# Causal multi-head attention followed by a gated product-key feed-forward layer

A Trainium2 kernel in raw Bass, and a series of changes to it. Each change is traced through the code, then its result is given.

The first block projects the tokens. For each batch `b` and half `u` it splits queries and keys into three bf16 parts in `qs`, a ring of `QS` = 4 slots indexed by `n = 2 * b + u` modulo `QS`, and, except for the last batch, whose stores come in the second block, stores them to `q_scr` and `k_scr`. The second block walks 16 groups of four heads: `load_parts` fetches operands, the tensor engine follows `GROUP_ORDER` (x for max chunks, s for scores, p for products), the vector engine reduces the maxima and the scalar engine does the exponentials. The third block normalises the attention output and runs the feed-forward part. Explicit semaphore counts order most of the work across engines and DMAs; some semaphores start with a credit such as `FREE`, `ONE` or `PV_START`.

## The inputs

The reference program's inputs, by name, type and shape:

~~~text
L0_attn_x: float32 [4, 1024, 128]
L0_attn_W_qkv: float32 [384, 128]
L0_attn_b_qkv: float32 [384]
L0_attn_W_o: float32 [128, 128]
L0_attn_b_o: float32 [128]
L0_ffn_Wg: float32 [128, 512]
L0_ffn_bg: float32 [512]
L0_ffn_Wu: float32 [128, 512]
L0_ffn_bu: float32 [512]
L0_ffn_Wd: float32 [512, 128]
L0_ffn_bd: float32 [128]
L0_ffn_Wq: float32 [128, 512]
L0_ffn_keys: float32 [4, 64, 2, 64]
L0_ffn_down_embed: float32 [512, 128]
L0_ffn_up_embed: float32 [512, 128]
~~~

## The kernel

This version passes the check below. Parts that the changes do not touch are left out, as marked.

~~~python
from contextlib import ExitStack
import concourse.bass as bass
from concourse import mybir
F32 = mybir.dt.float32
BF16 = mybir.dt.bfloat16
U32 = mybir.dt.uint32
ALU = mybir.AluOpType
ACT = mybir.ActivationFunctionType
AX = mybir.AxisListType
P = 128
BATCH, SEQ, D = 4, 1024, 128
HEADS, DH = 16, 8
TOKENS = BATCH * SEQ
TILES = TOKENS // P
CHUNK = 512
CHUNKS = TOKENS // CHUNK
TPC = CHUNK // P
HG = 4
GH = HEADS // HG
GROUPS = BATCH * HG
PARTS = 3
SPLIT_ROWS = PARTS * PARTS * DH
M_ROW = SPLIT_ROWS
VW = DH + 1
F = 512
FC = F // P
NEXP = 512
NK = 64
RH = 4
KPH = 8
XIN = NEXP // NK
EPS = 1e-5
SM_SCALE = float(DH) ** -0.5
BIG = 3.0e38
MARKED = 2.9e38
FAR = 1.0e38
UNITS = []
# ... lines 38 to 45 left out
NU = len(UNITS)
PIECES = [(_k, _a) for _k in range(NU) for _a in range(2)]
PPG = len(PIECES)
HALF_PIECES = sum(2 for _half, _at, _w in UNITS if _half == 0)
DIAG_UNITS = [k for k, (h, at, w) in enumerate(UNITS) if at[0][0] >= 4 * h]
SPG = NU * GH
MPG = len(DIAG_UNITS) * GH
MAXC = []
for _i in range(SEQ // P - 1, -1, -1):
    _end = P * (_i + 1)
    for _part, (_c0, _c1) in enumerate([(0, CHUNK), (CHUNK, _end)] if _end > CHUNK else [(0, _end)]):
        for _hh in range(GH):
            MAXC.append((_i, _part, _hh, _c0, _c1))
CPG = len(MAXC)
AHEAD = 18
GROUP_ORDER = "xpxxpxsxxsxxsxxsxppxxsxsxxpxxxsspxxsxsxppxxsxxsxxxxxsspxsxxsxpxxsxsxpxssxxxpsxsxxsxs"
CARRIED = 4
COPY_AT = (12, 4)
X_SLOTS = 3
VG_AT = 41
FREE = 2
QS = 4
LOADS = 6
ONE = 1
S_BANK, O_BANK, X_BANK = 0, 4, 5
PV_START = 4
M_STEPS = 6
NCAND = 2 * KPH + 2 * (KPH - 2)
PE_ORDER = ("out3-1 hid1+1 sim3+1 sum+2 mix0 exp0+1 hid2+1 hid3+1 exp1+1 exp2+1 mix1 out0 out1 mix2 exp3+1 "
             "turn+2 mix3 sim0+2 out2 sim1+2 hid0+2 sim2+2").split()
ACT_ORDER = ("g0+1 cs2+1 sq-1 g1+1 e4 sp+2 e5 cs3+1 d0+1 g2+1 g3+1 d1+1 x0+1 e6 l0+1 e7 d2+1 d3+1 xt+2 e0+1 "
              "e1+1 cs0+2 x1+1 e2+1 l1+1 cs1+2 e3+1").split()
DVE_ORDER = ("w1-1 m6-1 nb0 m7-1 norm+1 w2-1 cand1 t1 w3-1 m0 m1 den1 m2 top0+1 m3 h0+1 nb1 h1+1 top1+1 m4 "
              "cand0+1 m5 top2+1 w0 h2+1 h3+1 fin-1 t0+1 top3+1 den0+1").split()
POOL_ORDER = ("s1 s2 add1-1 low0 rstd+1 add2-1 add3-1 low1 s3 weigh+2 s0+1 add0 pow-1").split()
FIRST_ROUND, LAST_ROUND = -2, CHUNKS
def step_of(word):
    name = word.rstrip("+-0123456789")
    rest = word[len(name):]
    at = next((i for i, ch in enumerate(rest) if ch in "+-"), len(rest))
    return name, int(rest[:at]) if at else None, int(rest[at:]) if at < len(rest) else 0
def rounds(order):
    for c in range(FIRST_ROUND, LAST_ROUND + 1):
# ... lines 89 to 92 left out
RING_ITEMS = []
# ... lines 94 to 100 left out
RING_AT = {item: n for n, item in enumerate(RING_ITEMS)}
RING = 3
def by_act(n):
    return sum(item[0] != "up" for item in RING_ITEMS[:n + 1])
def by_dve(n):
    return sum(item[0] == "up" for item in RING_ITEMS[:n + 1])
def wait_alone(eng, signal, value, done):
    if not isinstance(value, int):
        value = eng.to_reg(value)
    eng.wait_ge(done, 1)
    eng.wait_ge(signal, value)
def build(nc, x, W_qkv, b_qkv, W_o, b_o, Wg, bg, Wu, bu, Wd, bd, Wq, keys, down, up, out):
    q_scr = nc.dram_tensor("q_scr", [GROUPS, GH, 5, DH, SEQ], BF16).ap()
    k_scr = nc.dram_tensor("k_scr", [GROUPS, GH, PARTS, DH, SEQ], BF16).ap()
    m_scr = nc.dram_tensor("m_scr", [GROUPS, P, PARTS * 32], BF16).ap()
    o_scr = nc.dram_tensor("o_scr", [GROUPS, P, SEQ], F32).ap()
    r_scr = nc.dram_tensor("r_scr", [BATCH, P, P], F32).ap()
    with ExitStack() as ctx:
        def sb(name, shape, dt=F32):
            return ctx.enter_context(nc.sbuf_tensor(name, shape, dt))
        def sem(name):
            return ctx.enter_context(nc.semaphore(name))
        ps = ctx.enter_context(nc.psum_tensor("ps", [P, 8, 512], F32))
# ... lines 124 to 148 left out
        xT_ready = sem("xT_ready")
        xT_read = sem("xT_read")
        qk_ready = sem("qk_ready")
        v_ready = sem("v_ready")
        q_read = sem("q_read")
        v_read = sem("v_read")
        r_made = sem("r_made")
        p2_made = sem("p2_made")
        p3_made = sem("p3_made")
        qk_stored = [sem(f"qk_stored{u}") for u in range(QS)]
        p3_stored = [sem(f"p3_stored{u}") for u in range(QS)]
        pads_made = sem("pads_made")
        xop_loaded = [sem(f"xop_loaded{u}") for u in range(2)]
        sop_loaded = [sem(f"sop_loaded{u}") for u in range(2)]
        mrow_loaded = [sem(f"mrow_loaded{u}") for u in range(2)]
        mx_ready = sem("mx_ready")
        mx_read = sem("mx_read")
        m_chain = sem("m_chain")
        m_stored = sem("m_stored")
        v_staged = sem("v_staged")
# ... lines 169 to 212 left out
        out_stored = [sem(f"out_stored{u}") for u in range(2)]
        x_chunks = x.rearrange("b (h t p) d -> (b h) p t d", h=SEQ // CHUNK, p=P)
        out_chunks = out.rearrange("b (h t p) d -> (b h) p t d", h=SEQ // CHUNK, p=P)
        xbT = sb("xbT", [P, CHUNKS, CHUNK])
        dn = sb("dn", [P, BATCH, P])
        attO = sb("attO", [P, 2, CHUNK])
        rcpB = sb("rcpB", [P, 2, CHUNK])
        Os = sb("Os", [P, 2, CHUNK])
        def load_dens(eng, b):
            for g in range(HG):
                src = o_scr[b * HG + g].rearrange("(h r) t -> h r t", r=32)[:, DH, :].rearrange("h (k t) -> h k t", t=P)
                eng.dma_start(dn[32 * g:32 * g + 32, b, :], src).then_inc(dn_loaded, 16)
        def load_att(eng, c):
            b, u = divmod(c, 2)
            rows = o_scr[b * HG:(b + 1) * HG].rearrange("g (h r) t -> (g h) r t", r=32)
            eng.dma_start(attO[:, u, :], rows[:, 0:DH, CHUNK * u:CHUNK * (u + 1)]).then_inc(att_loaded[u], 16)
            each = r_scr[b].rearrange("(h k) t -> h (k t)", k=SEQ // P)[:, CHUNK * u:CHUNK * (u + 1)]
            eng.dma_start(rcpB[:, u, :], each.unsqueeze(1).broadcast_to([HEADS, DH, CHUNK])).then_inc(att_loaded[u], 16)
        operands = ctx.enter_context(ExitStack())
        vaug = operands.enter_context(nc.sbuf_tensor("vaug", [P, GROUPS, SEQ // P, GH, VW], F32))
        qs = operands.enter_context(nc.sbuf_tensor("qs", [P, QS, 2, PARTS, CHUNK], BF16))
        Qx, Kx, Qa, Ka = [operands.enter_context(nc.sbuf_tensor(name, [P, 2, GH, SEQ], BF16))
                          for name in ("Qx", "Kx", "Qa", "Ka")]
        def q_part(b, u, s):
            return q_scr[bass.ds(b * HG, HG), :, s, :, CHUNK * u:CHUNK * (u + 1)].rearrange("n h d t -> (n h) d t")
        def k_part(b, u, s):
            return k_scr[bass.ds(b * HG, HG), :, s, :, CHUNK * u:CHUNK * (u + 1)].rearrange("n h d t -> (n h) d t")
        def load_parts(eng, qdst, kdst, g, done):
            rows = PARTS * DH
            for r in range(PARTS):
                src = q_scr[g, :, r:r + PARTS, :, :].rearrange("n h s d t -> (n s d) h t")
                eng.dma_start(qdst[rows * r:rows * (r + 1), :, :], src).then_inc(done, 16)
                eng.dma_start(kdst[rows * r:rows * (r + 1), :, :],
                              k_scr[g].rearrange("n h s d t -> (n s d) h t")).then_inc(done, 16)
        STORES = 6
        def store_parts(sp, b):
            for u in range(2):
                sp.wait_ge(p2_made, 4 * b + 2 * u + 2)
                slot = (2 * b + u) % QS
                for s in (0, 1, 3, 4):
                    sp.dma_start(q_part(b, u, s), qs[:, slot, 0, s % PARTS, :]).then_inc(qk_stored[slot], 16)
                for s in (0, 1):
                    sp.dma_start(k_part(b, u, s), qs[:, slot, 1, s, :]).then_inc(qk_stored[slot], 16)
        with ExitStack() as phase:
            def sa(name, shape, dt=F32):
                return phase.enter_context(nc.sbuf_tensor(name, shape, dt))
            wqkv_nat = sa("wqkv_nat", [P, 3, P])
            wo_nat = sa("wo_nat", [P, P])
            down_nat = sa("down_nat", [P, FC, D])
            wq_nat = sa("wq_nat", [P, F])
            kbdT = sa("kbdT", [P, 4, P])
            WqT = sa("WqT", [P, 4, P])
# ... lines 265 to 269 left out
            with nc.Block() as block:
                @block.sync
                def _(sp):
                    for signal in (s_ready, *o_stored, o_read):
                        sp.sem_inc(signal, ONE)
                    sp.dma_start(down_nat[:], down.rearrange("(c p) d -> p c d", p=P)).then_inc(prep_loaded, 16)
                    sp.dma_start(wq_nat[:], Wq).then_inc(prep_loaded, 16)
                    sp.dma_start(wo_nat[:], W_o).then_inc(prep_loaded, 16)
                    sp.wait_ge(kbd_zeroed, 1)
                    for p in range(2):
                        for h in range(RH):
                            hl = h % 2
                            sp.dma_start(kbdT[64 * hl:64 * hl + 64, 2 * p + h // 2, 64 * hl:64 * hl + 64],
                                         keys[h, :, p, :]).then_inc(prep_loaded, 16)
                    sp.dma_start(Wg_sb[:], Wg).then_inc(wts_loaded, 16)
                    sp.dma_start(Wu_sb[:], Wu).then_inc(wts_loaded, 16)
                    sp.dma_start(Wd_sb[:], Wd.rearrange("(c p) d -> p c d", p=P)).then_inc(wts_loaded, 16)
                    sp.dma_start(up_sb[:], up.rearrange("(c p) d -> p c d", p=P)).then_inc(wts_loaded, 16)
                    for i, bias in enumerate((bg, bu)):
                        sp.dma_start(bgu[:, i, :], bias.rearrange("(c p) -> p c", p=P),
                                     allow_slow_non_contiguous=True).then_inc(wts_loaded, 16)
                    sp.dma_start(bd_col[:], bd.rearrange("(p o) -> p o", o=1),
                                 allow_slow_non_contiguous=True).then_inc(wts_loaded, 16)
                    for b in range(BATCH - 1):
                        store_parts(sp, b)
                    for u in range(2):
                        sp.wait_ge(qk_stored[u], STORES * 16)
                        sp.wait_ge(p3_stored[u], 32)
                    sp.wait_ge(pads_made, 2)
                    load_parts(sp, Qx[:, 0], Kx[:, 0], bass.ds(0, 1), xop_loaded[0])
                    sp.wait_ge(wts_loaded, 16 * 7)
                @block.gpsimd
                def _(pool):
                    pool.memset(ident[:], 0.0).then_inc(consts_made, 1)
                    pool.wait_ge(consts_made, 1)
                    pool.affine_select(out=ident[:], in_=ident[:], compare_op=ALU.not_equal, fill=1.0, base=0,
                                       pattern=[[1, P]], channel_multiplier=-1).then_inc(consts_made, 1)
                    pool.memset(kbdT[:], 0.0).then_inc(kbd_zeroed, 1)
                    pool.memset(vaug[:], 1.0).then_inc(consts_made, 1)
                    pool.memset(mhalf[:], -0.5)
                    pool.wait_ge(consts_made, 2)
                    pool.tensor_scalar(center[:], ident[:], -1.0 / D, None, ALU.add).then_inc(consts_made, 1)
                    pool.memset(Kx[:], 0.0).then_inc(pads_made, 1)
                    for b in range(BATCH):
                        for u in range(2):
                            n = 2 * b + u
                            if b > 1:
                                pool.wait_ge(p3_stored[n % QS], 32)
                            for w in range(2):
                                pool.wait_ge(p2_made, 2 * n + w + 1)
                                pool.tensor_tensor(qs[:, n % QS, w, 2, :], rf[:, u, w, :], qs[:, n % QS, w, 1, :],
                                                   ALU.subtract).then_inc(p3_made, 1)
                            if b < BATCH - 1:
                                pool.wait_ge(p3_made, 2 * n + 2)
                                pool.dma_start(q_part(b, u, 2), qs[:, n % QS, 0, 2, :]).then_inc(
                                    p3_stored[n % QS], 16)
                                pool.dma_start(k_part(b, u, 2), qs[:, n % QS, 1, 2, :]).then_inc(
                                    p3_stored[n % QS], 16)
                @block.scalar
                def _(act):
                    act.dma_start(wqkv_nat[:], W_qkv.rearrange("(c p) d -> p c d", p=P)).then_inc(wqkv_loaded, 16)
                    bqkv = b_qkv.rearrange("(w p) -> p w", w=3)
                    act.dma_start(bqk[:], bqkv[:, 0:2], allow_slow_non_contiguous=True).then_inc(wqkv_loaded, 16)
                    act.dma_start(bo_col[:], b_o.rearrange("(p o) -> p o", o=1),
                                  allow_slow_non_contiguous=True).then_inc(wqkv_loaded, 16)
                    act.dma_start(bv_row[:], b_qkv.rearrange("(w d) -> w d", w=3)[2:3, :].broadcast_to([P, D])).then_inc(wqkv_loaded, 16)
                    for u in range(2):
                        act.dma_start(xin[:, u, :, :], x_chunks[u]).then_inc(x_loaded[u], 16)
                    def turned_weights(n, bank, dst):
                        act.wait_ge(wT_ready, n)
                        src = ps[:, bank, 0:dst.free_size()]
                        if len(dst.shape) == 3:
                            src = src.rearrange("p (a b) -> p a b", b=P)
                        act.activation(dst, src, ACT.Copy).then_inc(wT_read, 1)
                    turned_weights(1, 0, WqkvT[:, :, :])
                    act.wait_ge(wqkv_loaded, 64)
                    act.sem_inc(q_read, 2 * FREE)
                    for b in range(BATCH):
                        for u in range(2):
                            n = 2 * b + u
                            if b < BATCH - 1:
                                act.wait_ge(xT_ready, n + 1)
                                act.dma_start(xin[:, u, :, :], x_chunks[n + 2]).then_inc(x_loaded[u], 16)
                            act.wait_ge(xT_read, n + 1 + FREE)
                            act.activation(xbT[:, n, :], xT[:, u, :], ACT.Identity, bias=bo_col[:, 0:1]).then_inc(xb_made, 1)
                            if b > 1:
                                act.wait_ge(qk_stored[n % QS], STORES * 16)
                            for w in range(2):
                                act.wait_ge(qk_ready, 2 * n + w + 1)
                                if b > 0:
                                    act.wait_ge(r_made, 2 * (n - 2) + w + 1)
                                act.activation(qf[:, u, w, :], ps[:, 2 + 2 * w + u, :], ACT.Identity,
                                               bias=bqk[:, w:w + 1])
                                act.activation(qs[:, n % QS, w, 0, :], ps[:, 2 + 2 * w + u, :], ACT.Identity,
                                               bias=bqk[:, w:w + 1]).then_inc(q_read, 1)
                    for n, (bank, dst) in enumerate(((1, WoC[:, :]), (2, downT[:, :]), (3, WqT[:, :, :]),
                                                     (4, kbd[:, :, :]), (5, Wsim[:, :, :]))):
                        turned_weights(n + 2, bank, dst)
# ... lines 368 to 419 left out
                def _(dve):
                    dve.sem_inc(xT_read, FREE)
                    dve.sem_inc(v_read, FREE)
                    dve.memset(Qx[:], 0.0).then_inc(pads_made, 1)
                    dve.wait_ge(consts_made, 3)
                    dve.wait_ge(wqkv_loaded, 64)
                    def copy_turned(b, u):
                        n = 2 * b + u
                        dve.wait_ge(xT_ready, n + 1)
                        if b > 0:
                            dve.wait_ge(v_ready, n - 1)
                            dve.wait_ge(xb_made, n - 1)
                        dve.tensor_copy(xT[:, u, :], ps[:, u, :]).then_inc(xT_read, 1)
                    def split(b, u):
                        n = 2 * b + u
                        for w in range(2):
                            dve.wait_ge(q_read, 2 * n + w + 1 + 2 * FREE)
                            if b > 0:
                                dve.wait_ge(p3_made, 2 * (n - 2) + w + 1)
                            dve.tensor_tensor(rf[:, u, w, :], qf[:, u, w, :], qs[:, n % QS, w, 0, :],
                                              ALU.subtract).then_inc(r_made, 1)
                            dve.wait_ge(r_made, 2 * n + w + 1)
                            dve.tensor_copy(qs[:, n % QS, w, 1, :], rf[:, u, w, :]).then_inc(p2_made, 1)
                        dve.wait_ge(v_ready, n + 1)
                        for t in range(TPC):
                            dst = vaug[:, b * HG:(b + 1) * HG, TPC * u + t, :, 0:DH]
                            last = dve.tensor_tensor(dst, ps[:, 6 + u, P * t:P * (t + 1)].rearrange(
                                "p (g h d) -> p g h d", g=HG, d=DH), bv_row[:].rearrange(
                                "p (g h d) -> p g h d", g=HG, d=DH), ALU.add)
                        last.then_inc(v_read, 1)
                    copy_turned(0, 0)
                    copy_turned(0, 1)
                    for b in range(BATCH - 1):
                        for u in range(2):
                            split(b, u)
                            copy_turned(b + 1, u)
                    split(BATCH - 1, 0)
                    split(BATCH - 1, 1)
        with ExitStack() as phase:
            def sa(name, shape, dt=F32):
                return phase.enter_context(nc.sbuf_tensor(name, shape, dt))
            probs = sa("probs", [P, 2, GH, 2 * CHUNK])
            Vg = sa("Vg", [P, 2, SEQ // P, GH, VW])
            tri = sa("tri", [P, CHUNK])
            junk = sa("junk", [P, 4, CHUNK], BF16)
            mx = sa("mx", [P, GH, SEQ // P, 2])
            mm_ = sa("rowmax", [P, 32])
            mr = sa("mr", [P, 32])
            msp = sa("msp", [P, PARTS * 32], BF16)
            mT = sa("mT", [P, PARTS * 32], BF16)
            with nc.Block() as block:
                @block.sync
                def _(sp):
                    def m_rows(g, u, reg):
                        sp.wait_ge(m_chain, M_STEPS * (g + 1))
                        sp.dma_start(m_scr[reg].rearrange("n p c -> (n p) c"), mT[:]).then_inc(m_stored, 16)
                        sp.wait_ge(m_stored, 16 * (g + 1))
                        src = m_scr[reg].rearrange("n (b c) (s r) -> b (n s) c r", b=4, s=PARTS)
                        for blk in range(4):
                            dst = Qa[M_ROW:M_ROW + PARTS, u, :, :].rearrange(
                                "s h (i b r) -> s b (h i) r", b=4, r=32)[:, blk]
                            sp.dma_start(dst, src[blk]).then_inc(mrow_loaded[u], 16)
                    load_parts(sp, Qx[:, 1], Kx[:, 1], bass.ds(1, 1), xop_loaded[1])
                    store_parts(sp, BATCH - 1)
                    for u in range(2):
                        sp.wait_ge(p3_made, 4 * (BATCH - 1) + 2 * u + 2)
                        sp.dma_start(q_part(BATCH - 1, u, 2), qs[:, (2 * BATCH - 2 + u) % QS, 0, 2, :]).then_inc(
                            qk_stored[(2 * BATCH - 2 + u) % QS], 16)
                        sp.dma_start(k_part(BATCH - 1, u, 2), qs[:, (2 * BATCH - 2 + u) % QS, 1, 2, :]).then_inc(
                            qk_stored[(2 * BATCH - 2 + u) % QS], 16)
                    sp.wait_ge(pads_made, 5)
                    load_parts(sp, Qa[:, 0], Ka[:, 0], bass.ds(0, 1), sop_loaded[0])
                    for u in range(2):
                        for slot, stores in ((u, 2 * STORES), (u + 2, 2 * STORES + 2)):
                            sp.wait_ge(qk_stored[slot], 16 * stores)
                        sp.wait_ge(p3_stored[u], 64)
                        sp.wait_ge(p3_stored[u + 2], 32)
                    m_rows(0, 0, bass.ds(0, 1))
                    def store_o(n, half):
                        sp.wait_ge(o_read, 2 * n + half + 1 + ONE)
                        sp.dma_start(o_scr[bass.ds(n, 1), :, CHUNK * half:CHUNK * (half + 1)].rearrange(
                            "n p t -> (n p) t"), Os[:, half, :]).then_inc(o_stored[half], 16)
                    def load_next_max(n, u):
                        sp.wait_ge(mx_read, CPG * (n - 1))
                        load_parts(sp, Qx[:, u], Kx[:, u], bass.ds(n, 1), xop_loaded[u])
                    def group(n, u, ahead):
                        sp.wait_ge(s_ready, SPG * n + ONE)
                        load_parts(sp, Qa[:, 1 - u], Ka[:, 1 - u], bass.ds(n + 1, 1), sop_loaded[1 - u])
                        store_o(n, 0)
                        if ahead:
                            load_next_max(n + 3, 1 - u)
                        m_rows(n + 1, 1 - u, bass.ds(n + 1, 1))
                        store_o(n, 1)
                    load_next_max(2, 0)
                    with sp.Fori(0, GROUPS // 2 - 2) as i:
                        for u in range(2):
                            group(2 * i + u, u, True)
                    group(GROUPS - 4, 0, True)
                    group(GROUPS - 3, 1, False)
                    group(GROUPS - 2, 0, False)
                    for half in range(2):
                        sp.wait_ge(o_stored[half], 16 * HG * (BATCH - 1) + ONE)
                    for b in range(BATCH - 1):
                        load_dens(sp, b)
                    store_o(GROUPS - 1, 0)
                    sp.wait_ge(rcp_made, 1)
                    sp.dma_start(r_scr[0:BATCH - 1].rearrange("b p t -> p b t"),
                                 dn[:, 0:BATCH - 1, :]).then_inc(rcp_stored, 16)
                    sp.wait_ge(rcp_stored, 16)
                    for c in range(2):
                        load_att(sp, c)
                    store_o(GROUPS - 1, 1)
                @block.gpsimd
                def _(pool):
                    pool.memset(tri[:], 0.0).then_inc(consts_made, 1)
                    pool.wait_ge(consts_made, 5)
                    pool.affine_select(out=tri[:, CHUNK - P:CHUNK], in_=tri[:, CHUNK - P:CHUNK], compare_op=ALU.is_ge,
                                       fill=-BIG, base=0, pattern=[[-1, P]], channel_multiplier=1).then_inc(pads_made, 1)
                    pool.memset(Qa[:], 0.0).then_inc(pads_made, 1)
                    pool.memset(Ka[:], 1.0).then_inc(pads_made, 1)
                    def group(n):
                        for r, k in enumerate(DIAG_UNITS):
                            step = UNITS[k][1][1][3]
                            for hh in range(GH):
                                wait_alone(pool, exp_done, SPG * n + GH * k + hh + 1 + FREE, pads_made)
                                diag = probs[:, k % 2, hh, 0:2 * step].rearrange("p (a c) -> p a c", a=2)[:, :, 0:P]
                                pool.affine_select(out=diag, in_=diag, compare_op=ALU.is_ge, fill=0.0, base=0,
                                                   pattern=[[0, 2], [1, P]], channel_multiplier=-1).then_inc(masked, 1)
                    with pool.Fori(0, GROUPS) as n:
                        group(n)
                @block.scalar
                def _(act):
                    act.sem_inc(exp_done, FREE)
                    def copy_out(n, half):
                        act.wait_ge(pv_done, PPG * n + (HALF_PIECES if half == 0 else PPG) + PV_START)
                        act.wait_ge(o_stored[half], 16 * n + ONE)
                        act.activation(Os[:, half, :], ps[:, O_BANK, :], ACT.Copy).then_inc(o_read, 1)
                    def group(n):
                        for e in range(SPG):
                            k, hh = divmod(e, GH)
                            width = UNITS[k][2]
                            if e == COPY_AT[0]:
                                copy_out(n, 0)
                            if e == COPY_AT[1] and not isinstance(n, int):
                                copy_out(n - 1, 1)
                            if hh == 0:
                                act.wait_ge(pv_done, PPG * n + 2 * (k - 1) + PV_START)
                            act.wait_ge(s_ready, SPG * n + e + 1 + ONE)
                            bank = S_BANK + 2 * (e % 2)
                            act.activation(probs[:, k % 2, hh, 0:width],
                                           ps[:, bank:bank + 2, :].rearrange("p a c -> p (a c)")[:, 0:width],
                                           ACT.Exp, scale=SM_SCALE).then_inc(exp_done, 1)
                    group(0)
                    with act.Fori(1, GROUPS) as n:
                        group(n)
                    copy_out(GROUPS - 1, 1)
                @block.tensor
                def _(pe):
                    pe.sem_inc(pv_done, PV_START)
                    def max_chunk(base, f, u, load):
                        i, part, hh, c0, c1 = MAXC[f]
                        if f == 0:
                            pe.wait_ge(xop_loaded[u], load)
                        if not (isinstance(base, int) and base + f < X_SLOTS):
                            pe.wait_ge(mx_read, base + f + 1 - X_SLOTS)
                        pe.matmul(ps[:, X_BANK + f % X_SLOTS, 0:c1 - c0], Qx[:, u, hh, P * i:P * (i + 1)],
                                  Kx[:, u, hh, c0:c1], start=True, stop=True).then_inc(mx_ready, 1)
                    def products(n, u, r):
                        k, place = PIECES[r]
                        half, tiles, width = UNITS[k]
                        if r == 0:
                            pe.wait_ge(o_read, 2 * n + ONE)
                            pe.wait_ge(v_staged, n + 3)
                        if r == HALF_PIECES:
                            pe.wait_ge(o_read, 2 * n + 1 + ONE)
                        if place == 0 and k in DIAG_UNITS:
                            pe.wait_ge(masked, MPG * n + GH * (DIAG_UNITS.index(k) + 1))
                        elif place == 0:
                            pe.wait_ge(exp_done, SPG * n + GH * (k + 1) + FREE)
                        j, q0, w, off = tiles[place]
                        for hh in range(GH):
# ... lines 601 to 604 left out
                    def scores(n, u, e, load):
                        k, hh = divmod(e, GH)
                        if e == 0:
                            pe.wait_ge(sop_loaded[u], LOADS * 16 * load)
                            pe.wait_ge(mrow_loaded[u], 4 * 16 * load)
                        pe.wait_ge(exp_done, SPG * n + e + 1)
# ... lines 611 to 617 left out
                    for f in range(AHEAD):
                        max_chunk(CPG, f, 1, LOADS * 16)
                    def group(n, u, turn, last):
                        e = f = r = 0
                        for step in GROUP_ORDER:
                            if step == "s":
                                scores(n, u, e, turn + 1)
                                e += 1
                            elif step == "p":
                                if r >= CARRIED:
                                    products(n, u, r - CARRIED)
                                elif not isinstance(n, int) or n > 0:
                                    products(n - 1, 1 - u, PPG - CARRIED + r)
                                r += 1
                            else:
                                if f + AHEAD < CPG and last < 2:
                                    max_chunk(CPG * (n + 1), f + AHEAD, 1 - u, 0)
                                elif f + AHEAD >= CPG and last < 1:
                                    max_chunk(CPG * (n + 2), f + AHEAD - CPG, u, LOADS * 16 * (turn + 2))
                                f += 1
                    group(0, 0, 0, 0)
                    group(1, 1, 0, 0)
                    with pe.Fori(0, GROUPS // 2 - 2) as i:
                        for u in range(2):
                            group(2 * i + 2 + u, u, i + 1, 0)
                    group(GROUPS - 2, 0, GROUPS // 2 - 1, 1)
                    group(GROUPS - 1, 1, GROUPS // 2 - 1, 2)
                    for r in range(PPG - CARRIED, PPG):
                        products(GROUPS - 1, 1, r)
                @block.vector
                def _(dve):
# ... lines 649 to 653 left out
                    def max_chunk(base, f):
                        i, part, hh, c0, c1 = MAXC[f]
                        w = c1 - c0
                        src = ps[:, X_BANK + f % X_SLOTS, 0:w]
                        if c1 == P * (i + 1):
                            wait_alone(dve, mx_ready, base + f + 1, pads_made)
                        else:
                            dve.wait_ge(mx_ready, base + f + 1)
                        if c1 == P * (i + 1):
                            dve.tensor_tensor_reduce(out=junk[:, f % 4, 0:w], in0=src, in1=tri[:, CHUNK - w:CHUNK], scale=1.0,
                                                     scalar=-BIG, op0=ALU.add, op1=ALU.max,
                                                     accum_out=mx[:, hh, i, 1:2]).then_inc(mx_read, 1)
                        else:
                            dve.tensor_reduce(mx[:, hh, i, 0:1], src, AX.X, ALU.max).then_inc(mx_read, 1)
                    def split_max(g):
                        c = M_STEPS * g
                        dve.wait_ge(mx_read, CPG * (g + 1))
                        dve.tensor_tensor(mm_[:].rearrange("p (h i) -> p h i", h=GH), mx[:, :, :, 0], mx[:, :, :, 1],
                                          ALU.max).then_inc(m_chain, 1)
                        dve.wait_ge(m_chain, c + 1)
# ... lines 674 to 682 left out
                        dve.wait_ge(m_stored, 16 * g)
                        dve.transpose(mT[:], msp[:]).then_inc(m_chain, 1)
                    for f in range(CPG):
                        max_chunk(0, f)
                    split_max(0)
                    for f in range(AHEAD):
                        max_chunk(CPG, f)
                    def group(n, u, last):
                        for f in range(CPG):
                            if f == VG_AT and last < 2:
                                dve.wait_ge(pv_done, PPG * n + PV_START)
                                dve.tensor_copy(Vg[:, 1 - u, :, :, :], vaug[:, bass.ds(n + 1, 1), :, :, :].rearrange(
                                    "p n j h d -> p (n j) h d")).then_inc(v_staged, 1)
                            if f + AHEAD < CPG and last < 2:
                                max_chunk(CPG * (n + 1), f + AHEAD)
                            elif f + AHEAD >= CPG and last < 1:
                                max_chunk(CPG * (n + 2), f + AHEAD - CPG)
                            if f + AHEAD == CPG - 1 and last < 2:
                                split_max(n + 1)
                    with dve.Fori(0, GROUPS // 2 - 1) as i:
                        for u in range(2):
                            group(2 * i + u, u, 0)
                    group(GROUPS - 2, 0, 1)
                    group(GROUPS - 1, 1, 2)
                    for i, w in enumerate((Wd_sb, up_sb)):
                        dve.tensor_reduce(wsum[:, i, :], w[:], AX.X, ALU.add).then_inc(wsum_made, 1)
# ... lines 709 to 716 left out
        with ExitStack() as phase:
            def sa(name, shape, dt=F32):
                return phase.enter_context(nc.sbuf_tensor(name, shape, dt))
# ... lines 720 to 729 left out
            V = sa("V", [P, 2, TPC * RH, KPH])
            cand = sa("cand", [P, TPC * RH, NCAND])
            T = sa("T", [P, 2, TPC * RH, KPH])
# ... lines 733 to 736 left out
            S = sa("S", [P, TPC, RH, NEXP])
            A = sa("A", [P, TPC, RH, NEXP])
# ... lines 739 to 744 left out
            PRH = 2 * RH
            TURN, RING_BANK, AT, OUT, E_BANK = 0, 1, 4, 5, 6
            LAST = CHUNKS - 1
            def ring(item):
                return ps[:, RING_BANK + RING_AT[item] % RING, :]
            def tiles(t):
                return slice(P * t, P * (t + 1))
            with nc.Block() as block:
                @block.sync
                def _(sp):
                    for half in range(2):
                        sp.wait_ge(o_stored[half], 16 * GROUPS + ONE)
                    load_dens(sp, BATCH - 1)
                    sp.wait_ge(rcp_made, 2)
                    sp.dma_start(r_scr[BATCH - 1], dn[:, BATCH - 1, :]).then_inc(rcp_stored, 16)
                    sp.wait_ge(rcp_stored, 32)
                    for c in range(CHUNKS):
                        if c + 2 < CHUNKS:
                            sp.wait_ge(attnT_ready, c + 1)
                            load_att(sp, c + 2)
                        if c > 0:
                            sp.wait_ge(fin_ready, c)
                            sp.dma_start(out_chunks[c - 1], fin[:, (c - 1) % 2]).then_inc(out_stored[(c - 1) % 2], 16)
                    sp.wait_ge(fin_ready, CHUNKS)
                    sp.dma_start(out_chunks[LAST], fin[:, LAST % 2]).then_inc(out_stored[LAST % 2], 16)
                    for u in range(2):
                        sp.wait_ge(out_stored[u], 16 * CHUNKS // 2)
# ... lines 772 to 781 left out
                    def power(c):
                        pool.wait_ge(var_ready, c + 1)
                        pool.tensor_tensor(rstd[:, 0, c % 2, :], veps[:, 0, c % 2, :], mhalf[:],
                                           ALU.pow).then_inc(rstd_ready, 1)
                    def power2(c):
                        pool.wait_ge(var2_ready, c + 1)
                        pool.tensor_tensor(rstd[:, 1, c % 2, :], veps[:, 1, c % 2, :], mhalf[:],
                                           ALU.pow).then_inc(rstd2_ready, 1)
# ... lines 790 to 819 left out
                def _(act):
                    act.activation(eps_col[:], mhalf[:, 0:1], ACT.Copy, bias=EPS, scale=0.0).then_inc(consts_made, 1)
                    def spread(c, bank, which, made, done, var):
                        act.wait_ge(made, c + 1 if which == 0 else TPC * (c + 1))
                        for t in range(TPC):
                            if t >= 2 or c > 0:
                                act.wait_ge(done, TPC * c + t - 1)
                            act.activation(squares[:, t % 2, :], ps[:, bank, tiles(t)], ACT.Square, scale=float(D) ** -0.5,
                                           accum_out=ss[:, which, c % 2, t:t + 1]).then_inc(done, 1)
                        act.wait_ge(done, TPC * (c + 1))
                        act.activation(veps[:, which, c % 2, :], ss[:, which, c % 2, :], ACT.Identity,
                                       bias=eps_col[:, 0:1]).then_inc(var, 1)
                    def spread1(c):
                        spread(c, TURN, 0, y_ready, sq_done, var_ready)
                    def spread2(c):
                        spread(c, OUT, 1, out_ready, sq2_done, var2_ready)
# ... lines 836 to 861 left out
                    def exps8(c, p):
                        these = slice(PRH * p, PRH * (p + 1))
                        act.wait_ge(d8_ready, 2 * c + p + 1)
                        act.activation(D8[:, these, :], D8[:, these, :], ACT.Exp).then_inc(et_ready, 1)
                    def logs(c, p):
                        these = slice(PRH * p, PRH * (p + 1))
                        act.wait_ge(den_ready, 2 * c + p + 1)
                        act.activation(lnd[:, these], den[:, these], ACT.Ln).then_inc(ln_ready, 1)
# ... lines 870 to 875 left out
                    def experts(c, k):
                        act.wait_ge(ring_ready, RING_AT["down", c, k] + 1)
                        if c > 1:
                            act.wait_ge(wt_ready, TPC * (c - 1))
                        act.activation(sG[:, c % 2, k, :], ring(("down", c, k)), ACT.Silu).then_inc(ring_act, 1)
# ... lines 881 to 907 left out
                    def x1_turn(c):
                        pe.wait_ge(x1_ready, c + 1)
                        for t in range(TPC):
                            mm = pe.transpose(ps[:, TURN, tiles(t)], x1[:, t, :], ident[:])
                        mm.then_inc(x1T_ready, 1)
                    def sims(c, t):
                        pe.wait_ge(x1T_copied, 2 * c + 2)
                        freed(("sim", c, t))
                        pe.matmul(ring(("sim", c, t)), x1T[:, c % 2, tiles(t)], Wsim[:].rearrange("p a b -> p (a b)"),
                                  start=True, stop=True).then_inc(ring_ready, 1)
# ... lines 918 to 956 left out
                def _(dve):
# ... lines 958 to 974 left out
                    def best(c, t):
                        dve.wait_ge(ring_act, by_act(RING_AT["sim", c, t]))
                        for g in range(2 * RH):
                            last = dve.max(V[:, g // RH, RH * t + g % RH, :], sim[:, t, NK * g:NK * (g + 1)])
                        last.then_inc(top_made, 1)
                    def candidates(c, p):
                        these = slice(PRH * p, PRH * (p + 1))
# ... lines 982 to 989 left out
                    def thresholds(c, p):
                        dve.wait_ge(cand_made, 2 * c + p + 1)
                        for j in range(PRH * p, PRH * (p + 1)):
                            last = dve.max(T[:, c % 2, j, :], cand[:, j, :])
                        last.then_inc(t_ready, 1)
                    def dens(c, p):
                        these = slice(PRH * p, PRH * (p + 1))
                        dve.wait_ge(et_ready, 2 * c + p + 1)
                        dve.tensor_reduce(den[:, these], D8[:, these, :], AX.X, ALU.add).then_inc(den_ready, 1)
# ... lines 999 to 1042 left out
_INS = ["L0_attn_x", "L0_attn_W_qkv", "L0_attn_b_qkv", "L0_attn_W_o", "L0_attn_b_o", "L0_ffn_Wg", "L0_ffn_bg",
        "L0_ffn_Wu", "L0_ffn_bu", "L0_ffn_Wd", "L0_ffn_bd", "L0_ffn_Wq", "L0_ffn_keys", "L0_ffn_down_embed",
        "L0_ffn_up_embed"]
_OUTS = [((4, 1024, 128), "float32")]
def kernel(**inputs):
# ... lines 1048 to 1053 left out
    for name in _INS:
        a = _np.ascontiguousarray(inputs[name])
        arrays[f"in_{name}_dram"] = a
        args.append(nc.dram_tensor(f"in_{name}_dram", a.shape, _mybir.dt.from_np(a.dtype), kind="ExternalInput").ap())
    for i, (shape, dtype) in enumerate(_OUTS):
        dt = _mybir.dt.from_np(_np.dtype(dtype))
        args.append(nc.dram_tensor(f"out_{i}_dram", shape, dt, kind="ExternalOutput").ap())
# ... lines 1061 to 1065 left out
~~~

## The check

Each version is built for the chip and then run in the instruction-level simulator with its race detector on. The run must end, and the outputs must be finite and agree with the reference within bounds. A version can fail by a data race (a PSUM bank conflict among them), a semaphore race, a deadlock, NaN or inf, wrong values, a read of memory that it has not written, or a refusal by the build. The simulator fills memory that was never written with NaN and refuses most reads of bytes that still belong to an earlier tile.

## Change 1, to the kernel above

~~~diff
--- before.py
+++ after.py
@@ -62,10 +62,9 @@
 CARRIED = 4
 COPY_AT = (12, 4)
 X_SLOTS = 3
-VG_AT = 41
 FREE = 2
 QS = 4
-LOADS = 6
+LOADS = 8
 ONE = 1
 S_BANK, O_BANK, X_BANK = 0, 4, 5
 PV_START = 4
@@ -110,7 +109,7 @@
     eng.wait_ge(done, 1)
     eng.wait_ge(signal, value)
 def build(nc, x, W_qkv, b_qkv, W_o, b_o, Wg, bg, Wu, bu, Wd, bd, Wq, keys, down, up, out):
-    q_scr = nc.dram_tensor("q_scr", [GROUPS, GH, 5, DH, SEQ], BF16).ap()
+    q_scr = nc.dram_tensor("q_scr", [GROUPS, GH, PARTS, DH, SEQ], BF16).ap()
     k_scr = nc.dram_tensor("k_scr", [GROUPS, GH, PARTS, DH, SEQ], BF16).ap()
     m_scr = nc.dram_tensor("m_scr", [GROUPS, P, PARTS * 32], BF16).ap()
     o_scr = nc.dram_tensor("o_scr", [GROUPS, P, SEQ], F32).ap()
@@ -240,19 +239,22 @@
         def load_parts(eng, qdst, kdst, g, done):
             rows = PARTS * DH
             for r in range(PARTS):
-                src = q_scr[g, :, r:r + PARTS, :, :].rearrange("n h s d t -> (n s d) h t")
-                eng.dma_start(qdst[rows * r:rows * (r + 1), :, :], src).then_inc(done, 16)
+                for at, parts in ((0, slice(r, PARTS)), (PARTS - r, slice(0, r))):
+                    if parts.stop > parts.start:
+                        n = DH * (parts.stop - parts.start)
+                        eng.dma_start(qdst[rows * r + DH * at:rows * r + DH * at + n, :, :], q_scr[g, :, parts, :, :].rearrange(
+                            "n h s d t -> (n s d) h t")).then_inc(done, 16)
                 eng.dma_start(kdst[rows * r:rows * (r + 1), :, :],
                               k_scr[g].rearrange("n h s d t -> (n s d) h t")).then_inc(done, 16)
-        STORES = 6
+        STORES = 4
         def store_parts(sp, b):
             for u in range(2):
                 sp.wait_ge(p2_made, 4 * b + 2 * u + 2)
-                slot = (2 * b + u) % QS
-                for s in (0, 1, 3, 4):
-                    sp.dma_start(q_part(b, u, s), qs[:, slot, 0, s % PARTS, :]).then_inc(qk_stored[slot], 16)
                 for s in (0, 1):
-                    sp.dma_start(k_part(b, u, s), qs[:, slot, 1, s, :]).then_inc(qk_stored[slot], 16)
+                    sp.dma_start(q_part(b, u, s), qs[:, (2 * b + u) % QS, 0, s, :]).then_inc(
+                        qk_stored[(2 * b + u) % QS], 16)
+                    sp.dma_start(k_part(b, u, s), qs[:, (2 * b + u) % QS, 1, s, :]).then_inc(
+                        qk_stored[(2 * b + u) % QS], 16)
         with ExitStack() as phase:
             def sa(name, shape, dt=F32):
                 return phase.enter_context(nc.sbuf_tensor(name, shape, dt))
@@ -689,7 +691,7 @@
                         max_chunk(CPG, f)
                     def group(n, u, last):
                         for f in range(CPG):
-                            if f == VG_AT and last < 2:
+                            if f == 12 and last < 2:
                                 dve.wait_ge(pv_done, PPG * n + PV_START)
                                 dve.tensor_copy(Vg[:, 1 - u, :, :, :], vaug[:, bass.ds(n + 1, 1), :, :, :].rearrange(
                                     "p n j h d -> p (n j) h d")).then_inc(v_staged, 1)
~~~

The change keeps three parts per query in `q_scr` instead of five, has `load_parts` read rotated rows as split loads, resets `LOADS` and `STORES`, and moves the `Vg` copy to `f == 12`. Two things are to be checked: whether every wait scaled by `LOADS` or `STORES` matches the transfers actually issued, and whether the earlier `pv_done` wait can be met without stalling the tensor engine.

For `r` = 0 `load_parts` issues one query load, since `slice(0, 0)` is skipped; for `r` = 1 and 2 it issues two each, and there is one key load per `r`. That is 5 + 3 = 8 transfers, equal to `LOADS`. Row block `r` receives parts r, r+1, r+2 modulo 3, all of which are stored.

`store_parts` issues two query and two key stores per `u`, equal to `STORES`. Each slot is used twice, so slots 0 and 1 end at 128 and slots 2 and 3 at 128 + 32 = 160, exactly `16 * stores`. The scalar engine's wait for 64 is one round; a slot's second round waits on `p2_made`, which follows that wait.

The `Vg` copy needs every piece of group n-1, the last readers of `Vg[:, 1 - u]`. Four of them are carried, and `GROUP_ORDER` places the fourth p after eleven x. With `X_SLOTS` = 3, x step 15 (from 0) is the first to need vector step 12, behind the copy. The tensor engine has issued the carried pieces by then, so no circle forms.

Verdict: it passes the check.

Result: the version passed the check.

## Change 2, to the kernel above

~~~diff
--- before.py
+++ after.py
@@ -293,7 +293,7 @@
                     for b in range(BATCH - 1):
                         store_parts(sp, b)
                     for u in range(2):
-                        sp.wait_ge(qk_stored[u], STORES * 16)
+                        sp.wait_ge(qk_stored[u], STORES * 16 + ONE)
                         sp.wait_ge(p3_stored[u], 32)
                     sp.wait_ge(pads_made, 2)
                     load_parts(sp, Qx[:, 0], Kx[:, 0], bass.ds(0, 1), xop_loaded[0])
@@ -314,7 +314,7 @@
                         for u in range(2):
                             n = 2 * b + u
                             if b > 1:
-                                pool.wait_ge(p3_stored[n % QS], 32)
+                                pool.wait_ge(p3_stored[u], 32 * (b - 1))
                             for w in range(2):
                                 pool.wait_ge(p2_made, 2 * n + w + 1)
                                 pool.tensor_tensor(qs[:, n % QS, w, 2, :], rf[:, u, w, :], qs[:, n % QS, w, 1, :],
~~~

The change raises the sync engine's first `qk_stored[u]` wait by `ONE` and makes the pool wait on `p3_stored[u]` at `32 * (b - 1)`. Two things are to be checked: whether `qk_stored[u]` at `STORES * 16 + ONE` is reached and orders all batch-0 stores before `load_parts`, and whether the `p3_stored[u]` wait orders the stores reading `qs` slot `n % QS` before its overwrite.

`qk_stored[u]` starts at zero: the loop that adds `ONE` covers only `s_ready`, `*o_stored` and `o_read`. Batch 0 issues six stores from slot `u`, worth 96; batch 2 issues six more, 96 to 192. The new threshold is `STORES * 16 + ONE` = 97. Batch 0 cannot reach it, so it needs one of batch 2's stores. Those six are issued with no wait between them and may finish in any order, and each alone lifts 96 past 97. The wait therefore has no single increment that satisfies it, which is a semaphore race.

A chip's data would not be harmed: batch 2's stores follow the scalar engine's wait for 96, so any pass at 97 comes after all batch-0 stores.

In the pool, `b` = 2 waits 32 for slot `u` itself. At `b` = 3 the slot is `u + 2`, and `p3_stored[u]` at 64 covers batch 2's stores, issued later on the same queue over the same 16 engines. The Trainium skill's "DMA: Bandwidth & Descriptors" says a later completion on one engine's queue means earlier reads are finished, so this overwrite is ordered. The first wait decides.

Verdict: it fails with a semaphore race.

Result: the version failed with a semaphore race.

~~~text
SemaphoreRace: SP (I-120) waits for semaphore $118 qk_stored0 >= 97, which can be met by SP (I-104) (incremented it to 112) and also by SP (I-109) (incremented it to 192): on hardware the wait may pass after either.
~~~

## Change 3, to the kernel above

~~~diff
--- before.py
+++ after.py
@@ -353,7 +353,7 @@
                             act.wait_ge(xT_read, n + 1 + FREE)
                             act.activation(xbT[:, n, :], xT[:, u, :], ACT.Identity, bias=bo_col[:, 0:1]).then_inc(xb_made, 1)
                             if b > 1:
-                                act.wait_ge(qk_stored[n % QS], STORES * 16)
+                                act.wait_ge(qk_stored[u], STORES * 16 * (b - 1))
                             for w in range(2):
                                 act.wait_ge(qk_ready, 2 * n + w + 1)
                                 if b > 0:
~~~

The change makes the scalar engine, before refilling `qs` for batches 2 and 3, wait on `qk_stored[u]` at `STORES * 16 * (b - 1)` instead of on the slot's own semaphore. Two things are to be checked: whether at `b == 3` that wait orders the batch-1 stores from slot `n % QS` before the overwrite, and whether its count is reached without depending on the waiting activations.

`qk_stored[u]` receives six stores from batch 0 and six from batch 2, 96 each. At `b` = 2, `n % QS` equals `u`, so the wait for 96 is batch 0's own round. At `b` = 3 the slot is `u + 2`, last read by batch 1's stores, and the wait is `qk_stored[u]` at 192, all twelve stores. The sync engine issued batch 1's stores before batch 2's on the same queue, and each store pairs 128 partitions with 16 outer rows, so all 16 engines take part. The Trainium skill's "DMA: Bandwidth & Descriptors" states that on one engine's queue a later completion means earlier descriptors have finished reading. The overwrite only needs the reads finished, so the slot is free.

The 96 cannot be met by a mixture, because batch 2's stores wait for `p2_made` 10 or 12, which follow this wait. The 192 needs every increment. Batch 2's stores depend on activations for n = 4 and 5, which precede n = 6 and 7 on the scalar queue, and on `split(2, 0)` and `split(2, 1)`, which need nothing from batch 3's activations. Both counts are reached.

Verdict: it passes the check.

Result: the version passed the check.

## Change 4, on top of change 1

~~~diff
--- before.py
+++ after.py
@@ -57,8 +57,8 @@
         for _hh in range(GH):
             MAXC.append((_i, _part, _hh, _c0, _c1))
 CPG = len(MAXC)
-AHEAD = 18
-GROUP_ORDER = "xpxxpxsxxsxxsxxsxppxxsxsxxpxxxsspxxsxsxppxxsxxsxxxxxsspxsxxsxpxxsxsxpxssxxxpsxsxxsxs"
+AHEAD = 20
+GROUP_ORDER = "psxxxpxxsxxsxsxpxspxxsxxpxxxspxxssxxsxpxsxxxsxpxxxsxspsxxsxpxxsxsxxsxpxxsxpxsxsxsxsx"
 CARRIED = 4
 COPY_AT = (12, 4)
 X_SLOTS = 3
@@ -355,7 +355,7 @@
                             act.wait_ge(xT_read, n + 1 + FREE)
                             act.activation(xbT[:, n, :], xT[:, u, :], ACT.Identity, bias=bo_col[:, 0:1]).then_inc(xb_made, 1)
                             if b > 1:
-                                act.wait_ge(qk_stored[n % QS], STORES * 16)
+                                act.wait_ge(qk_stored[u], STORES * 16 * (b - 1))
                             for w in range(2):
                                 act.wait_ge(qk_ready, 2 * n + w + 1)
                                 if b > 0:
~~~

The change sets `AHEAD` to 20 with a new `GROUP_ORDER`, and makes the scalar engine wait on `qk_stored[u]` at `STORES * 16 * (b - 1)`. Two things are to be checked: whether that wait orders the earlier stores from `qs` slot `n % QS` before its overwrite, and whether the new order keeps all `mx_read`, `exp_done`, `o_read` and `pv_done` waits satisfiable.

`qk_stored[u]` gets four stores from batch 0 and four from batch 2. At `b` = 2 the wait for 64 is slot `u`'s own round, since batch 2's stores follow it through `p2_made`. At `b` = 3 the slot is `u + 2` and the wait is 128, every increment. Batch 1's stores preceded batch 2's on the sync queue over the same 16 engines; by the Trainium skill's "DMA: Bandwidth & Descriptors", a later completion there means earlier reads are finished.

`GROUP_ORDER` has 48 x, 24 s and 12 p. The fourth p follows ten x, before x step 15, which first needs vector step 12 behind the `Vg` copy. Elsewhere the `mx_read` wait of x step f needs only vector step f - 3, and both engines use `f + AHEAD`.

The fifth, seventh, ninth and eleventh p open units 0 to 3 after 6, 10, 14 and 19 scores; 4, 8, 12 and 16 are needed, which also lets `copy_out` raise `o_read` at `e` = 4 and 12. Scores 3, 7, 11, 15, 19, 23 first need a new unit's exponential, requiring 2, 4, 6, 8, 10, 12 pieces; 2, 5, 7, 9, 10, 12 are issued.

Verdict: it passes the check.

Result: the version passed the check.

## Change 5, on top of change 4

~~~diff
--- before.py
+++ after.py
@@ -355,7 +355,7 @@
                             act.wait_ge(xT_read, n + 1 + FREE)
                             act.activation(xbT[:, n, :], xT[:, u, :], ACT.Identity, bias=bo_col[:, 0:1]).then_inc(xb_made, 1)
                             if b > 1:
-                                act.wait_ge(qk_stored[u], STORES * 16 * (b - 1))
+                                act.wait_ge(qk_stored[n % QS], STORES * 16)
                             for w in range(2):
                                 act.wait_ge(qk_ready, 2 * n + w + 1)
                                 if b > 0:
~~~

The change makes the scalar engine, before refilling `qs`, wait on `qk_stored[n % QS]` at `STORES * 16` instead of on `qk_stored[u]` at a count that grows with `b`. Two things are to be checked: whether `store_parts` brings each slot's semaphore to that count after its first use, and whether the fixed count covers every reuse of a slot that this loop makes.

`store_parts` issues two query and two key stores for each `b` and `u`, all on `qk_stored[(2 * b + u) % QS]`, so each use of a slot adds 64. Slots 0 and 1 get batch 0's round and slots 2 and 3 get batch 1's. The scalar engine waits for `STORES * 16` = 64 on that same slot, so the count is reached by exactly the stores that read it. These stores need `p2_made` up to 8 only, from batches 0 and 1, which precede every waiting activation.

`n` runs from 0 to 7 over four slots, so each slot is refilled once: n = 4, 5 reuse slots 0, 1 and n = 6, 7 reuse slots 2, 3. A fixed count of one round is therefore enough. It cannot be met by a later round, because a slot's second stores wait for `p2_made` values from the split that follows this very activation.

Parts 0 and 1 are covered by these four stores. Part 2 is rewritten only by the pool, behind `pool.wait_ge(p3_stored[n % QS], 32)`. The closing waits of 128 and 160 remain the full totals.

Verdict: it passes the check.

Result: the version passed the check.

## Change 6, on top of change 4

~~~diff
--- before.py
+++ after.py
@@ -62,9 +62,10 @@
 CARRIED = 4
 COPY_AT = (12, 4)
 X_SLOTS = 3
+VG_AT = 41
 FREE = 2
 QS = 4
-LOADS = 8
+LOADS = 6
 ONE = 1
 S_BANK, O_BANK, X_BANK = 0, 4, 5
 PV_START = 4
@@ -355,7 +356,7 @@
                             act.wait_ge(xT_read, n + 1 + FREE)
                             act.activation(xbT[:, n, :], xT[:, u, :], ACT.Identity, bias=bo_col[:, 0:1]).then_inc(xb_made, 1)
                             if b > 1:
-                                act.wait_ge(qk_stored[u], STORES * 16 * (b - 1))
+                                act.wait_ge(qk_stored[n % QS], STORES * 16)
                             for w in range(2):
                                 act.wait_ge(qk_ready, 2 * n + w + 1)
                                 if b > 0:
~~~

The change defines `VG_AT` as 41, sets `LOADS` to 6, and makes the scalar engine wait on `qk_stored[n % QS]` at `STORES * 16`. Two things are to be checked: whether waits of `LOADS * 16` per load on `xop_loaded` and `sop_loaded` cover every transfer that `load_parts` issues, and whether the `qk_stored[n % QS]` wait covers the stores reading the `qs` slot about to be overwritten.

`load_parts` in the version it starts from issues one query load for `r` = 0, two each for `r` = 1 and 2, and a key load per `r`: eight transfers of 16, so one load raises its semaphore by 128. `LOADS` is now 6. `max_chunk` begins each group with `pe.wait_ge(xop_loaded[u], load)`, and `load` counts in units of `LOADS * 16`, so the first load of an operand buffer is awaited at 96.

The eight transfers are issued back to back with no wait between them. Any six raise `xop_loaded[0]` to 96, so the tensor engine may start group 0 while two of the transfers into `Qx[:, 0]` or `Kx[:, 0]` have not landed. That is a semaphore race, and on the chip a matmul over incomplete operands. `sop_loaded` has the same shortfall in `scores`, which runs after the opening max chunks.

At the other place each slot receives 64 per use, and the scalar engine awaits `STORES * 16` = 64 on the slot that it refills once, so that wait holds. `VG_AT` is read by no line, because the copy tests `f == 12`. The undersized load count decides.

Verdict: it fails with a semaphore race.

Result: the version failed with a semaphore race.

~~~text
SemaphoreRace: PE (I-1292) waits for semaphore $127 xop_loaded0 >= 96, which can be met by SP (I-110) (incremented it to 16), SP (I-111) (incremented it to 32), SP (I-112) (incremented it to 48), SP (I-113) (incremented it to 64), SP (I-114) (incremented it to 80), SP (I-115) (incremented it to 96) and also by SP (I-112) (incremented it to 48), SP (I-113) (incremented it to 64), SP (I-114) (incremented it to 80), SP (I-115) (incremented it to 96), SP (I-116) (incremented it to 112), SP (I-117) (incremented it to 128): on hardware the wait may pass after either.
~~~

## Change 7, on top of change 4

~~~diff
--- before.py
+++ after.py
@@ -109,7 +109,7 @@
     eng.wait_ge(done, 1)
     eng.wait_ge(signal, value)
 def build(nc, x, W_qkv, b_qkv, W_o, b_o, Wg, bg, Wu, bu, Wd, bd, Wq, keys, down, up, out):
-    q_scr = nc.dram_tensor("q_scr", [GROUPS, GH, PARTS, DH, SEQ], BF16).ap()
+    q_scr = nc.dram_tensor("q_scr", [GROUPS, GH, 5, DH, SEQ], BF16).ap()
     k_scr = nc.dram_tensor("k_scr", [GROUPS, GH, PARTS, DH, SEQ], BF16).ap()
     m_scr = nc.dram_tensor("m_scr", [GROUPS, P, PARTS * 32], BF16).ap()
     o_scr = nc.dram_tensor("o_scr", [GROUPS, P, SEQ], F32).ap()
@@ -355,7 +355,7 @@
                             act.wait_ge(xT_read, n + 1 + FREE)
                             act.activation(xbT[:, n, :], xT[:, u, :], ACT.Identity, bias=bo_col[:, 0:1]).then_inc(xb_made, 1)
                             if b > 1:
-                                act.wait_ge(qk_stored[u], STORES * 16 * (b - 1))
+                                act.wait_ge(qk_stored[n % QS], STORES * 16)
                             for w in range(2):
                                 act.wait_ge(qk_ready, 2 * n + w + 1)
                                 if b > 0:
~~~

The change declares `q_scr` with five parts per head instead of `PARTS`, and makes the scalar engine wait on `qk_stored[n % QS]` at `STORES * 16`. Two things are to be checked: whether every part of `q_scr` that `load_parts` reads is one that the stores write, and whether the new wait covers all stores reading the `qs` slot before its overwrite.

The stores write `q_scr` parts 0 and 1 in `store_parts` and part 2 from the pool, or from the sync engine for the last batch. `load_parts` reads `slice(r, PARTS)` and `slice(0, r)` for `r` = 0 to 2, and `PARTS` is 3, so no index passes 2. Parts 3 and 4 are space that nothing reads or writes. The wider dimension only lengthens the steps between heads and between groups: `q_part` and `load_parts` both index the same tensor, heads still merge with groups in `(n h)`, and parts 0 to 2 stay adjacent for `(n s d)`. The transfer counts stay at 8 and 4, matching `LOADS` and `STORES`.

For the wait, `store_parts` adds 4 × 16 = 64 to `qk_stored[n % QS]` per use of a slot. At `b` = 2 slots 0 and 1 hold batch 0's 64, and at `b` = 3 slots 2 and 3 hold batch 1's. Each slot is refilled once, and its second round of stores needs `p2_made` from after the refill, so 64 means exactly the four stores that read parts 0 and 1. Part 2 is guarded by the pool's `p3_stored[n % QS]` wait at 32.

Verdict: it passes the check.

Result: the version passed the check.
